# First version of a fused pre-normalised agent-attention block: five hand-synchronised instruction streams with double-buffered PSUM banks, shared SBUF regions and a per-image hardware loop

A Trainium2 kernel in raw Bass, reviewed for correctness before it was run.

## The reference

~~~python
import numpy as np
import jax
import jax.numpy as jnp
def _softmax(x, axis=-1):
    return jax.nn.softmax(x, axis=axis)
def _gelu(x):
    return jax.nn.gelu(x, approximate=True)
def _silu(x):
    return jax.nn.silu(x)
def _sigmoid(x):
    return jax.nn.sigmoid(x)
def _layernorm(x, axis=-1, eps=1e-5):
    m = jnp.mean(x, axis=axis, keepdims=True)
    v = jnp.var(x, axis=axis, keepdims=True)
    return (x - m) / jnp.sqrt(v + eps)
def _scatter_add(tgt, idx, src, axis=0):
    return tgt.at[idx].add(src)
def _segment_sum(src, seg, n):
    return jax.ops.segment_sum(src, seg, n)
kernel_name = 'mk_conv_preact_d1_conv_nchw256_dfad9e'
def setup_inputs(seed: int = 0):
    np.random.seed(seed)
    _w = jnp.asarray
    def _rec_inputs():
        import jax
        import jax.numpy as jnp
        _gk = jax.random.key(seed)
        x = -0.0002091 + 1 * jax.random.normal(jax.random.fold_in(_gk, 1), (32, 256, 56, 56), jnp.float32)
        return x
    x = _rec_inputs()
    def _L0_conv_setup():
        import jax, jax.numpy as jnp
        import numpy as np
        B, C, H, W = (32, 256, 56, 56)
        HEADS, AG, GROUPS = (8, 49, 32)
        N = H * W
        HEAD_DIM = C // HEADS
        POOL = 7
        def group_norm(x, w, b, groups=GROUPS, eps=1e-05):
            Bn, Cn, Hn, Wn = x.shape
            xg = x.reshape(Bn, groups, Cn // groups, Hn, Wn)
            m = xg.mean(axis=(2, 3, 4), keepdims=True)
            v = xg.var(axis=(2, 3, 4), keepdims=True)
            xn = ((xg - m) / jnp.sqrt(v + eps)).reshape(Bn, Cn, Hn, Wn)
            return xn * w[None, :, None, None] + b[None, :, None, None]
        def conv1x1(x, w):
            return jnp.einsum('bchw,oc->bohw', x, w)
        key = jax.random.key(seed)
        ks = jax.random.split(key, 16)
        s = 0.02
        d = {}
        d['x'] = jax.random.normal(ks[0], (B, C, H, W), jnp.float32)
        for i, p in enumerate(['q', 'k', 'v', 'p']):
            d[p + '_w'] = jax.random.normal(ks[1 + i], (C, C), jnp.float32) * s
            d[p + '_gw'] = jnp.ones((C,), jnp.float32)
            d[p + '_gb'] = jnp.zeros((C,), jnp.float32)
        d['dwc_w'] = jax.random.normal(ks[5], (C, 1, 3, 3), jnp.float32) * s
        d['dwc_b'] = jnp.zeros((C,), jnp.float32)
        d['an_bias'] = jax.random.normal(ks[6], (HEADS, AG, 7, 7), jnp.float32) * s
        d['na_bias'] = jax.random.normal(ks[7], (HEADS, AG, 7, 7), jnp.float32) * s
        d['ah_bias'] = jax.random.normal(ks[8], (1, HEADS, AG, W, 1), jnp.float32) * s
        d['aw_bias'] = jax.random.normal(ks[9], (1, HEADS, AG, 1, W), jnp.float32) * s
        d['ha_bias'] = jax.random.normal(ks[10], (1, HEADS, W, 1, AG), jnp.float32) * s
        d['wa_bias'] = jax.random.normal(ks[11], (1, HEADS, 1, W, AG), jnp.float32) * s
        return d
    _L0_conv_all = _L0_conv_setup()
    _L0_conv_in = {k: v for k, v in _L0_conv_all.items() if k in ('q_w', 'q_gw', 'q_gb', 'k_w', 'k_gw', 'k_gb', 'v_w', 'v_gw', 'v_gb', 'p_w', 'p_gw', 'p_gb', 'dwc_w', 'dwc_b', 'an_bias', 'na_bias', 'ah_bias', 'aw_bias', 'ha_bias', 'wa_bias', )}
    del _L0_conv_all
    return {
        "x": x,
        "L0_conv_q_w": _L0_conv_in["q_w"],
        "L0_conv_q_gw": _L0_conv_in["q_gw"],
        "L0_conv_q_gb": _L0_conv_in["q_gb"],
        "L0_conv_k_w": _L0_conv_in["k_w"],
        "L0_conv_k_gw": _L0_conv_in["k_gw"],
        "L0_conv_k_gb": _L0_conv_in["k_gb"],
        "L0_conv_v_w": _L0_conv_in["v_w"],
        "L0_conv_v_gw": _L0_conv_in["v_gw"],
        "L0_conv_v_gb": _L0_conv_in["v_gb"],
        "L0_conv_p_w": _L0_conv_in["p_w"],
        "L0_conv_p_gw": _L0_conv_in["p_gw"],
        "L0_conv_p_gb": _L0_conv_in["p_gb"],
        "L0_conv_dwc_w": _L0_conv_in["dwc_w"],
        "L0_conv_dwc_b": _L0_conv_in["dwc_b"],
        "L0_conv_an_bias": _L0_conv_in["an_bias"],
        "L0_conv_na_bias": _L0_conv_in["na_bias"],
        "L0_conv_ah_bias": _L0_conv_in["ah_bias"],
        "L0_conv_aw_bias": _L0_conv_in["aw_bias"],
        "L0_conv_ha_bias": _L0_conv_in["ha_bias"],
        "L0_conv_wa_bias": _L0_conv_in["wa_bias"],
    }
def reference(x, L0_conv_q_w, L0_conv_q_gw, L0_conv_q_gb, L0_conv_k_w, L0_conv_k_gw, L0_conv_k_gb, L0_conv_v_w, L0_conv_v_gw, L0_conv_v_gb, L0_conv_p_w, L0_conv_p_gw, L0_conv_p_gb, L0_conv_dwc_w, L0_conv_dwc_b, L0_conv_an_bias, L0_conv_na_bias, L0_conv_ah_bias, L0_conv_aw_bias, L0_conv_ha_bias, L0_conv_wa_bias):
    import jax
    import jax.numpy as jnp
    def _L0_conv_ref(x, q_w, q_gw, q_gb, k_w, k_gw, k_gb, v_w, v_gw, v_gb, p_w, p_gw, p_gb, dwc_w, dwc_b, an_bias, na_bias, ah_bias, aw_bias, ha_bias, wa_bias):
        import jax, jax.numpy as jnp
        import numpy as np
        B, C, H, W = (32, 256, 56, 56)
        HEADS, AG, GROUPS = (8, 49, 32)
        N = H * W
        HEAD_DIM = C // HEADS
        POOL = 7
        def group_norm(x, w, b, groups=GROUPS, eps=1e-05):
            Bn, Cn, Hn, Wn = x.shape
            xg = x.reshape(Bn, groups, Cn // groups, Hn, Wn)
            m = xg.mean(axis=(2, 3, 4), keepdims=True)
            v = xg.var(axis=(2, 3, 4), keepdims=True)
            xn = ((xg - m) / jnp.sqrt(v + eps)).reshape(Bn, Cn, Hn, Wn)
            return xn * w[None, :, None, None] + b[None, :, None, None]
        def conv1x1(x, w):
            return jnp.einsum('bchw,oc->bohw', x, w)
        scale = HEAD_DIM ** (-0.5)
        q = group_norm(conv1x1(x, q_w), q_gw, q_gb)
        k = group_norm(conv1x1(x, k_w), k_gw, k_gb)
        v = group_norm(conv1x1(x, v_w), v_gw, v_gb)
        at = q.reshape(B, C, POOL, H // POOL, POOL, W // POOL).mean(axis=(3, 5))
        at = at.reshape(B, HEADS, HEAD_DIM, AG).transpose(0, 1, 3, 2)
        qh = q.reshape(B, HEADS, HEAD_DIM, N).transpose(0, 1, 3, 2)
        kh = k.reshape(B, HEADS, HEAD_DIM, N).transpose(0, 1, 3, 2)
        vh = v.reshape(B, HEADS, HEAD_DIM, N).transpose(0, 1, 3, 2)
        pb1 = jax.image.resize(an_bias, (HEADS, AG, H, W), 'bilinear').reshape(1, HEADS, AG, N)
        pb2 = (ah_bias + aw_bias).reshape(1, HEADS, AG, N)
        agent_attn = jax.nn.softmax(jnp.einsum('bhad,bhnd->bhan', at * scale, kh) + pb1 + pb2, axis=-1)
        agent_v = jnp.einsum('bhan,bhnd->bhad', agent_attn, vh)
        ab1 = jax.image.resize(na_bias, (HEADS, AG, H, W), 'bilinear').reshape(1, HEADS, AG, N).transpose(0, 1, 3, 2)
        ab2 = (ha_bias + wa_bias).reshape(1, HEADS, N, AG)
        q_attn = jax.nn.softmax(jnp.einsum('bhnd,bhad->bhna', qh * scale, at) + ab1 + ab2, axis=-1)
        xo = jnp.einsum('bhna,bhad->bhnd', q_attn, agent_v)
        xo = xo.transpose(0, 2, 1, 3).reshape(B, N, C)
        dw = jax.lax.conv_general_dilated(v, dwc_w, (1, 1), 'SAME', feature_group_count=C, dimension_numbers=('NCHW', 'OIHW', 'NCHW')) + dwc_b[None, :, None, None]
        xo = xo + dw.transpose(0, 2, 3, 1).reshape(B, N, C)
        xo = xo.transpose(0, 2, 1).reshape(B, C, H, W)
        return group_norm(conv1x1(xo, p_w), p_gw, p_gb)
    def _gn(v, G=32, eps=1e-5):
        B_, C_, H_, W_ = v.shape
        g = v.reshape(B_, G, C_ // G, H_, W_)
        m = jnp.mean(g, axis=(2, 3, 4), keepdims=True)
        s = jnp.var(g, axis=(2, 3, 4), keepdims=True)
        return ((g - m) / jnp.sqrt(s + eps)).reshape(v.shape)
    def _ln_c(v, eps=1e-6):
        m = jnp.mean(v, axis=1, keepdims=True)
        s = jnp.var(v, axis=1, keepdims=True)
        return (v - m) / jnp.sqrt(s + eps)
    def _ln_t(v, eps=1e-5):
        m = jnp.mean(v, axis=-1, keepdims=True)
        s = jnp.var(v, axis=-1, keepdims=True)
        return (v - m) / jnp.sqrt(s + eps)
    def _to_tokens(v):
        B_, C_, H_, W_ = v.shape
        return v.reshape(B_, C_, H_ * W_).transpose(0, 2, 1)
    def _from_tokens(t, like):
        B_, C_, H_, W_ = like.shape
        return t.transpose(0, 2, 1).reshape(B_, C_, H_, W_)
    x = x + _L0_conv_ref(_gn(x), L0_conv_q_w, L0_conv_q_gw, L0_conv_q_gb, L0_conv_k_w, L0_conv_k_gw, L0_conv_k_gb, L0_conv_v_w, L0_conv_v_gw, L0_conv_v_gb, L0_conv_p_w, L0_conv_p_gw, L0_conv_p_gb, L0_conv_dwc_w, L0_conv_dwc_b, L0_conv_an_bias, L0_conv_na_bias, L0_conv_ah_bias, L0_conv_aw_bias, L0_conv_ha_bias, L0_conv_wa_bias)
    return x
_drawn_inputs = setup_inputs
def setup_inputs(seed=0):
    import zlib
    import numpy as np
    out = dict(_drawn_inputs(seed))
    spreads = {'L0_conv_q_gw': (1.0, 0.6),
     'L0_conv_q_gb': (0.0, 0.1),
     'L0_conv_k_gw': (1.0, 0.6),
     'L0_conv_k_gb': (0.0, 2.0),
     'L0_conv_v_gw': (1.0, 0.2),
     'L0_conv_v_gb': (0.0, 0.1),
     'L0_conv_p_gw': (1.0, 0.2),
     'L0_conv_p_gb': (0.0, 0.1),
     'L0_conv_dwc_b': (0.0, 0.1)}
    factors = {'L0_conv_q_w': 8.0,
     'L0_conv_an_bias': 64.0,
     'L0_conv_na_bias': 64.0,
     'L0_conv_ah_bias': 64.0,
     'L0_conv_aw_bias': 64.0,
     'L0_conv_ha_bias': 64.0,
     'L0_conv_wa_bias': 64.0}
    for name, (base, spread) in spreads.items():
        noise = np.random.default_rng([zlib.crc32(name.encode()), seed]).standard_normal(out[name].shape)
        drawn = base * np.exp(spread * noise) if base else spread * noise
        out[name] = jnp.asarray(drawn.astype(out[name].dtype))
    for name, factor in factors.items():
        out[name] = (out[name] * factor).astype(out[name].dtype)
    return out
~~~

## The kernel

A first version; none has passed the check yet.

The kernel computes the whole residual block for each image in one pass. It normalises x, runs the q, v and k projections, pools q into agents, does both softmax attentions with interpolated biases, adds the depthwise convolution, projects, normalises and adds x.
The bias tables are built once by matmul and kept in DRAM. Large SBUF regions serve several phases: `R1` holds agent scores, then query scores beside the query bias, and `R2` holds transposed v, then transposed query weights.
Within the per-image code, hand-overs between engines are counting semaphores whose targets are linear functions of the image index. The next image's x is prefetched while the current image is in its attention phase.

~~~python
from contextlib import ExitStack
import numpy as np
import concourse.bass as bass
from concourse import mybir
F32 = mybir.dt.float32
ALU = mybir.AluOpType
ACT = mybir.ActivationFunctionType
AX = mybir.AxisListType
P = 128
C = 256
HALVES = C // P
H = W = 56
N = H * W
HEADS = 8
HEAD_DIM = C // HEADS
AGENTS = 49
GRID = 7
CELL = H // GRID
PAIRS = HEADS // 2
PAIR = 2 * AGENTS
HALF_HEADS = HEADS // HALVES
HALF_AGENTS = HALF_HEADS * AGENTS
ALL_AGENTS = HEADS * AGENTS
GROUP = C // 32
SCALE = HEAD_DIM ** -0.5
EPS = 1e-5
RSQRT_GUESS = float(0x5F3759DF)
NEWTON = 3
ROWS = 8
CHUNK = ROWS * W
CHUNKS = H // ROWS
SUB = 112
SUBS = CHUNK // SUB
TILES = N // SUB
PATCHES = C // HEAD_DIM
BASIS_A = GRID * GRID + H
BASIS_B = W
GN_Q, GN_V, GN_K, GN_X, GN_P = range(5)
CV_PER = 2 * CHUNKS
CV_Q, CV_V, CV_K, CV_P = (j * CV_PER for j in range(4))
class Count:
    def __init__(self, sem, per, credit=0, unit=1):
        self.sem, self.per, self.credit, self.unit = sem, per, credit, unit
    def at(self, i, k):
        return i * (self.per * self.unit) + (k * self.unit + self.credit)
def attention_block(nc, B, a):
    ctx = ExitStack()
    with ctx:
        def sb(name, shape, dt=F32):
            return ctx.enter_context(nc.sbuf_tensor("sb_" + name, shape, dt))
        def sem(name):
            return ctx.enter_context(nc.semaphore(name))
        X = sb("x_norm", [P, HALVES, N])
        Q = sb("q", [P, HALVES, N])
        KP = sb("k_then_projection", [P, HALVES, N])
        V = sb("v_padded", [P, HALVES, (H + 2) * W])
        R1 = sb("scores", [P, 2, N])
        R2 = sb("transposed", [P, 2 * PAIRS * CHUNK])
        PT = sb("agent_weights_by_position", [P, 2, SUBS * PAIR])
        VG = sb("v_three_rows", [P, 2, PATCHES // 2, CHUNK])
        B1 = sb("agent_bias", [P, 4, CHUNK])
        Y = sb("attention_out", [P, 2, HALVES, CHUNK])
        XR = sb("x_again", [P, 2, HALVES, CHUNK])
        WT = sb("weights", [P, 4, HALVES, C])
        DW = sb("depthwise_diagonals", [P, PATCHES, 3, HEAD_DIM])
        CONST = sb("constants", [P, 2 * P + HEAD_DIM + 2 * HEAD_DIM])
        PAR = sb("params", [P, 5 * 2 * HALVES + HALVES])
        DWC = sb("depthwise_taps", [P, PATCHES * 3])
        M1 = sb("agents_for_k", [P, HALVES, HALF_AGENTS])
        M2 = sb("agents_for_q", [P, HALVES, HALF_AGENTS])
        AG = sb("pooled_q", [P, HALVES, AGENTS])
        AGV = sb("agent_v", [P, PAIRS, 2 * HEAD_DIM])
        AVS = sb("agent_v_channels", [P, PAIR])
        ST = sb("chunk_stats", [P, HALVES, CHUNKS, 6])
        MV = sb("channel_stats", [P, HALVES, 2])
        SQ = sb("squares", [P, HALVES])
        GS = sb("group_stats", [P, HALVES, 2])
        VAR = sb("group_variance", [P, HALVES])
        RS = sb("group_rsqrt", [P, HALVES])
        HALF_BITS = sb("halved_bits", [P, HALVES], mybir.dt.int32)
        MINUS_HALF = sb("minus_half_variance", [P, HALVES])
        AB = sb("scale_and_shift", [P, 5, 2, HALVES])
        MX = sb("chunk_maxima", [P, CHUNKS])
        MAX = sb("agent_maxima", [P, PAIRS])
        NM = sb("negative_maximum", [P, PAIRS])
        SUMS = sb("agent_sums", [P, PAIRS])
        QM = sb("query_maxima", [P, 2, SUBS * HEADS])
        QS = sb("query_sums", [P, 2, SUBS * HEADS])
        T1 = R1
        T2 = R1[:, 0, :].rearrange("p (s m) -> p s m", s=2)
        B2 = R1[:, 1, :].rearrange("p (s m) -> p s m", s=2)
        VT = R2[0:SUB, :].rearrange("p (n c) -> p n c", c=P)
        P2 = R2[:, :].rearrange("p (s g n) -> p s g n", s=2, g=PAIRS)
        V_IN = V[:, :, W:W + N]
        ident = CONST[:, 0:P]
        group_mean = CONST[:, P:2 * P]
        eye32 = CONST[:, 2 * P:2 * P + HEAD_DIM]
        pair_mask = CONST[:, 2 * P + HEAD_DIM:2 * P + 3 * HEAD_DIM]
        gn_par = PAR[:, 0:20].rearrange("p (n k t) -> p n k t", n=5, k=2)
        dwc_b = PAR[:, 20:22]
        CV = [ctx.enter_context(nc.psum_tensor(f"conv{j}", [P, 512], F32)) for j in range(2)]
        SC = [ctx.enter_context(nc.psum_tensor(f"score{j}", [P, 512], F32)) for j in range(2)]
        TR = [ctx.enter_context(nc.psum_tensor(f"turn{j}", [P, 512], F32)) for j in range(2)]
        YA = [ctx.enter_context(nc.psum_tensor(f"sum{j}", [P, 512], F32)) for j in range(2)]
        MISC = YA[1][:, 256:260]
        AVT = YA[1][0:PAIR, 0:P]
        b1_dram = nc.dram_tensor("agent_bias_table", [PAIRS, CHUNKS, PAIR, CHUNK], F32, kind="Internal").ap()
        b2_dram = nc.dram_tensor("query_bias_table", [CHUNKS, SUB, SUBS * ALL_AGENTS], F32, kind="Internal").ap()
        x_v = a["x"].rearrange("b (t p) n -> b p t n", p=P)
        out_v = a["out"].rearrange("b (t p) n -> b p t n", p=P)
        started = sem("started")
        s_const = sem("consts_loaded")
        s_zero = sem("zeroed")
        s_dwb = sem("depthwise_built")
        s_bmm = sem("bias_matmul")
        s_bev = sem("bias_copied")
        s_bst = sem("bias_stored")
        x_loaded = Count(sem("x_loaded"), 2 * CHUNKS, unit=16)
        gn_mv = Count(sem("gn_channel_stats_ready"), 5, 1)
        gn_mm = Count(sem("gn_group_stats_ready"), 5, 1)
        gn_read = Count(sem("gn_group_stats_read"), 5, 1)
        gn_ab = Count(sem("gn_scale_shift_ready"), 5, 1)
        x_norm = Count(sem("x_normalised"), HALVES, 0)
        v_norm = Count(sem("v_normalised"), HALVES, 0)
        cv_full = Count(sem("conv_bank_full"), 4 * CV_PER)
        cv_free = Count(sem("conv_bank_read"), 4 * CV_PER, 2)
        sc_full = Count(sem("score_bank_full"), PAIRS * CHUNKS + TILES)
        sc_free = Count(sem("score_bank_read"), PAIRS * CHUNKS + TILES, 2)
        tr_full = Count(sem("turn_bank_full"), 2 * CHUNKS + 2 * PAIRS * CHUNKS)
        tr_free = Count(sem("turn_bank_read"), 2 * CHUNKS + 2 * PAIRS * CHUNKS, 2)
        m2_ready = Count(sem("agents_for_q_ready"), 1)
        m1_ready = Count(sem("agents_for_k_ready"), 1)
        b1_loaded = [Count(sem(f"agent_bias_loaded{j}"), PAIRS * CHUNKS // 4, unit=16) for j in range(4)]
        b2_loaded = [Count(sem(f"query_bias_loaded{j}"), (CHUNKS + 1 - j) // 2, unit=16) for j in range(2)]
        nmx = Count(sem("agent_maximum_ready"), PAIRS)
        exp1 = Count(sem("agent_weights_ready"), PAIRS)
        pt_read = Count(sem("agent_weights_tile_read"), PAIRS * CHUNKS, 2)
        avs = Count(sem("agent_v_copied"), PAIRS)
        avt = Count(sem("agent_v_turned"), PAIRS)
        agv = Count(sem("agent_v_ready"), PAIRS)
        q_max = Count(sem("query_maxima_ready"), CHUNKS)
        q_sub = Count(sem("query_scores_shifted"), CHUNKS)
        q_exp = Count(sem("query_weights_ready"), CHUNKS)
        q_sum = Count(sem("query_sums_ready"), CHUNKS)
        q_mul = Count(sem("query_weights_scaled"), CHUNKS)
        dw_done = Count(sem("depthwise_done"), 2 * CHUNKS, 2)
        vg_loaded = [Count(sem(f"v_rows_loaded{j}"), CHUNKS, unit=16 * 12) for j in range(2)]
        y_full = Count(sem("attention_out_summed"), 2 * CHUNKS)
        y_free = Count(sem("attention_out_copied"), 2 * CHUNKS, 2)
        xr_loaded = [Count(sem(f"x_again_loaded{j}"), (CHUNKS + 1 - j) // 2, unit=16) for j in range(2)]
        p_affine = Count(sem("projection_normalised"), CHUNKS)
        res_done = Count(sem("residual_added"), CHUNKS, 1)
        stored = Count(sem("out_stored"), CHUNKS, unit=16)
        kp_free = Count(sem("projection_stored"), 1, 1)
        step = Count(sem("vector_step"), STEPS)
        def wait(eng, count, i, k, alone=False):
            eng.wait_ge(count.sem, count.at(i, k))
            if alone:
                eng.wait_ge(started, 1)
        block = ctx.enter_context(nc.Block())
        @block.sync
        def _(sp):
            for dst, src in ((WT[:, :, :, :], a["weights"].rearrange("p (j k o) -> p j k o", j=4, k=HALVES)),
                             (CONST[:, :], a["constants"]), (PAR[:, :], a["params"]),
                             (DWC[0:96, :], a["taps"]),
                             (Q[0:BASIS_A, 0, :], a["basis"][0:BASIS_A, :]),
                             (Q[0:BASIS_B, 1, :], a["basis"][BASIS_A:, :]),
                             (KP[0:BASIS_A, 0, 0:2 * ALL_AGENTS], a["bias_coefs"][0:BASIS_A, :]),
                             (KP[0:BASIS_B, 1, 0:2 * ALL_AGENTS], a["bias_coefs"][BASIS_A:, :])):
                sp.dma_start(dst, src).then_inc(s_const, 16)
            def load_x(i, c):
                for t in range(HALVES):
                    n = slice(c * CHUNK, (c + 1) * CHUNK)
                    sp.dma_start(X[:, t, n], x_v[i][:, t, n]).then_inc(x_loaded.sem, 16)
            for c in range(CHUNKS):
                load_x(0, c)
            sp.wait_ge(s_zero, 7)
            for p in range(PAIRS):
                sp.wait_ge(s_bev, CHUNKS * (p + 1))
                sp.dma_start(b1_dram[p].rearrange("c r n -> r c n"),
                             R1[0:PAIR, p % 2, :].rearrange("r (c n) -> r c n", c=CHUNKS)).then_inc(s_bst, 16)
            for c in range(CHUNKS):
                sp.wait_ge(s_bev, PAIRS * CHUNKS + SUBS * (c + 1))
                sp.dma_start(b2_dram[c], R2[0:SUB, (c % 2) * 1792:(c % 2) * 1792 + SUBS * ALL_AGENTS]).then_inc(s_bst, 16)
            sp.wait_ge(s_bst, 16 * (PAIRS + CHUNKS))
            def image(i, prefetch):
                def rows(c):
                    for t in range(HALVES):
                        n = 2 * c + t
                        if c == 0:
                            wait(sp, v_norm, i, t + 1, alone=True)
                        wait(sp, dw_done, i, n + 1 - 2, alone=True)
                        for s in range(3):
                            for q in range(4):
                                sp.dma_start(VG[32 * s:32 * s + 32, t, q, :],
                                             V[32 * q:32 * q + 32, t, (ROWS * c + s) * W:(ROWS * c + s) * W + CHUNK]
                                             ).then_inc(vg_loaded[t].sem, 16)
                for n in range(PAIRS * CHUNKS):
                    p, c = n // CHUNKS, n % CHUNKS
                    if n >= 4:
                        wait(sp, sc_free, i, n - 4 + 1, alone=True)
                    sp.dma_start(B1[0:PAIR, n % 4, :], b1_dram[p, c]).then_inc(b1_loaded[n % 4].sem, 16)
                    if n == 6:
                        rows(0)
                    if prefetch and n == 8:
                        wait(sp, cv_full, i, CV_P, alone=True)
                    if prefetch and 8 <= n < 8 + CHUNKS:
                        load_x(i + 1, n - 8)
                for c in range(CHUNKS):
                    if c == 0:
                        wait(sp, tr_full, i, TR_P2, alone=True)
                    if c >= 2:
                        wait(sp, sc_free, i, PAIRS * CHUNKS + SUBS * (c - 1), alone=True)
                    sp.dma_start(B2[0:SUB, c % 2, :], b2_dram[c]).then_inc(b2_loaded[c % 2].sem, 16)
                    if c:
                        rows(c)
                for c in range(CHUNKS):
                    wait(sp, res_done, i, c + 1 - 2 if c >= 2 else 0, alone=True)
                    sp.dma_start(XR[:, c % 2, :, :], x_v[i][:, :, c * CHUNK:(c + 1) * CHUNK]).then_inc(
                        xr_loaded[c % 2].sem, 16)
                    if c >= 1:
                        store(i, c - 1)
                store(i, CHUNKS - 1)
                wait(sp, stored, i, CHUNKS, alone=True)
                sp.sem_inc(kp_free.sem, 1)
            def store(i, c):
                wait(sp, res_done, i, c + 1, alone=True)
                sp.dma_start(out_v[i][:, :, c * CHUNK:(c + 1) * CHUNK], KP[:, :, c * CHUNK:(c + 1) * CHUNK]).then_inc(
                    stored.sem, 16)
            if B > 1:
                with sp.Fori(0, B - 1) as i:
                    image(i, True)
            image(B - 1, False)
        @block.gpsimd
        def _(pool):
            for s, credit in ((started, 1), (kp_free.sem, 1)):
                pool.sem_inc(s, credit)
            def norm_x(i, n):
                for t in range(HALVES):
                    if t == 0:
                        wait(pool, gn_ab, i, n, alone=True)
                    pool.tensor_scalar(X[:, t, :], X[:, t, :], AB[:, GN_X, 0, t:t + 1], AB[:, GN_X, 1, t:t + 1],
                                       ALU.mult, ALU.add).then_inc(x_norm.sem, 1)
            norm_x(0, 0)
            def image(i, prefetch):
                for t in range(HALVES):
                    if t == 0:
                        wait(pool, gn_ab, i, 1 + GN_V, alone=True)
                    v_in = V_IN[:, t, :]
                    pool.tensor_scalar(v_in, v_in, AB[:, GN_V, 0, t:t + 1], AB[:, GN_V, 1, t:t + 1],
                                       ALU.mult, ALU.add).then_inc(v_norm.sem, 1)
                def shift(c):
                    t2 = T2[0:SUB, c % 2, :].rearrange("p (m a) -> p m a", a=AGENTS)
                    wait(pool, q_max, i, c + 1)
                    pool.tensor_tensor(t2, t2, QM[0:SUB, c % 2, :].unsqueeze(2).broadcast_to([SUB, SUBS * HEADS, AGENTS]),
                                       ALU.subtract).then_inc(q_sub.sem, 1)
                def scale(c):
                    t2 = T2[0:SUB, c % 2, :].rearrange("p (m a) -> p m a", a=AGENTS)
                    wait(pool, q_sum, i, c + 1)
                    pool.tensor_tensor(t2, t2, QS[0:SUB, c % 2, :].unsqueeze(2).broadcast_to([SUB, SUBS * HEADS, AGENTS]),
                                       ALU.mult).then_inc(q_mul.sem, 1)
                shift(0)
                for c in range(CHUNKS):
                    scale(c)
                    if c + 1 < CHUNKS:
                        shift(c + 1)
                    if c == 0 and prefetch:
                        norm_x(i, 1 + GN_X)
                for c in range(CHUNKS):
                    wait(pool, p_affine, i, c + 1)
                    wait(pool, xr_loaded[c % 2], i, c // 2 + 1)
                    kp = KP[:, :, c * CHUNK:(c + 1) * CHUNK]
                    pool.tensor_tensor(kp, kp, XR[:, c % 2, :, :], ALU.add).then_inc(res_done.sem, 1)
            if B > 1:
                with pool.Fori(0, B - 1) as i:
                    image(i, True)
            image(B - 1, False)
        @block.scalar
        def _(act):
            for s, credit in ((cv_free.sem, 2), (tr_free.sem, 2), (y_free.sem, 2)):
                act.sem_inc(s, credit)
            act.wait_ge(s_zero, 7)
            for n in range(PAIRS * CHUNKS + TILES):
                act.wait_ge(s_bmm, n + 1)
                if n < PAIRS * CHUNKS:
                    p, c = n // CHUNKS, n % CHUNKS
                    if p >= 2 and c == 0:
                        act.wait_ge(s_bst, 16 * (p - 1))
                    act.copy(R1[0:PAIR, p % 2, c * CHUNK:(c + 1) * CHUNK], SC[n % 2][0:PAIR, 0:CHUNK]).then_inc(s_bev, 1)
                else:
                    c, s = (n - PAIRS * CHUNKS) // SUBS, n % SUBS
                    if c >= 2 and s == 0:
                        act.wait_ge(s_bst, 16 * (PAIRS + c - 1))
                    at = (c % 2) * 1792 + s * ALL_AGENTS
                    act.copy(R2[0:SUB, at:at + ALL_AGENTS], SC[n % 2][0:SUB, 0:ALL_AGENTS]).then_inc(s_bev, 1)
            act.wait_ge(s_bst, 16 * (PAIRS + CHUNKS))
            def image(i, prefetch):
                def conv_out(first, dst):
                    for c in range(CHUNKS):
                        for t in range(HALVES):
                            n = first + 2 * c + t
                            wait(act, cv_full, i, n + 1)
                            act.copy(dst[:, t, c * CHUNK:(c + 1) * CHUNK], CV[n % 2][:, 0:CHUNK]).then_inc(cv_free.sem, 1)
                def turned(n, dst):
                    wait(act, tr_full, i, n + 1)
                    act.copy(dst, TR[n % 2][0:dst.shape[0], 0:dst.shape[1] * dst.shape[2]].rearrange(
                        "p (u m) -> p u m", u=dst.shape[1])).then_inc(tr_free.sem, 1)
                conv_out(CV_Q, Q)
                conv_out(CV_V, V_IN)
                wait(act, kp_free, i, 0)
                conv_out(CV_K, KP)
                def vt(t):
                    if t:
                        wait(act, pt_read, i, 2 * CHUNKS)
                    for u in range(CHUNKS):
                        turned(TR_VT[t] + u, VT[:, SUBS * u:SUBS * (u + 1), :])
                def weights(p):
                    wait(act, nmx, i, p + 1)
                    act.activation(T1[0:PAIR, p % 2, :], T1[0:PAIR, p % 2, :], ACT.Exp, bias=NM[0:PAIR, p:p + 1],
                                   accum_out=SUMS[0:PAIR, p:p + 1]).then_inc(exp1.sem, 1)
                vt(0)
                weights(0)
                for p in range(PAIRS):
                    if p + 1 < PAIRS:
                        weights(p + 1)
                    for u in range(CHUNKS):
                        wait(act, pt_read, i, CHUNKS * p + u + 1 - 2)
                        turned(TR_PT[p] + u, PT[0:SUB, (CHUNKS * p + u) % 2, :].rearrange("p (u m) -> p u m", u=SUBS))
                    wait(act, pt_read, i, CHUNKS * (p + 1))
                    act.copy(AVS[:, :], YA[0][:, 0:PAIR]).then_inc(avs.sem, 1)
                    if p == 1:
                        vt(1)
                def query_weights(c):
                    wait(act, q_sub, i, c + 1)
                    act.activation(T2[0:SUB, c % 2, :], T2[0:SUB, c % 2, :], ACT.Exp).then_inc(q_exp.sem, 1)
                def projection_out(c):
                    for t in range(HALVES):
                        n = CV_P + 2 * c + t
                        wait(act, cv_full, i, n + 1)
                        act.copy(KP[:, t, c * CHUNK:(c + 1) * CHUNK], CV[n % 2][:, 0:CHUNK]).then_inc(cv_free.sem, 1)
                query_weights(0)
                for c in range(CHUNKS):
                    if c >= 2:
                        wait(act, y_full, i, 2 * (c - 1))
                    for p in range(PAIRS):
                        n = TR_P2 + PAIRS * c + p
                        wait(act, tr_full, i, n + 1)
                        act.copy(P2[0:PAIR, c % 2, p, :], TR[n % 2][0:PAIR, 0:CHUNK]).then_inc(tr_free.sem, 1)
                    for t in range(HALVES):
                        wait(act, y_full, i, 2 * c + t + 1)
                        if t == 0 and c >= 2:
                            wait(act, cv_full, i, CV_P + 2 * (c - 1))
                        act.activation(Y[:, c % 2, t, :], YA[t][:, 0:CHUNK], ACT.Identity,
                                       bias=dwc_b[:, t:t + 1]).then_inc(y_free.sem, 1)
                    if c:
                        projection_out(c - 1)
                    if c + 1 < CHUNKS:
                        query_weights(c + 1)
                projection_out(CHUNKS - 1)
                wait(act, gn_ab, i, 1 + (GN_P if prefetch else GN_X))
                for c in range(CHUNKS):
                    for t in range(HALVES):
                        kp = KP[:, t, c * CHUNK:(c + 1) * CHUNK]
                        last = act.activation(kp, kp, ACT.Identity, bias=AB[:, GN_P, 1, t:t + 1],
                                              scale=AB[:, GN_P, 0, t:t + 1])
                    last.then_inc(p_affine.sem, 1)
            if B > 1:
                with act.Fori(0, B - 1) as i:
                    image(i, True)
            image(B - 1, False)
        @block.vector
        def _(dve):
            for s, credit in ((sc_free.sem, 2), (res_done.sem, 1)):
                dve.sem_inc(s, credit)
            for n, z in enumerate((V[:, :, :], DW[:, :, :, :], M1[:, :, :], M2[:, :, :], AGV[:, :, :], VG[:, :, :, :])):
                dve.memset(z, 0.0).then_inc(s_zero, 1)
            dve.memset(R2[:, :], 0.0).then_inc(s_zero, 1)
            dve.wait_ge(s_zero, 7)
            dve.wait_ge(s_const, 16 * 8)
            for g in range(PATCHES):
                for dx in range(3):
                    last = dve.tensor_scalar(DW[0:96, g, dx, :], eye32[0:96, :], DWC[0:96, g * 3 + dx:g * 3 + dx + 1],
                                             None, ALU.mult)
            last.then_inc(s_dwb, 1)
            taken = [0]
            def chain(i, ins):
                taken[0] += 1
                ins.then_inc(step.sem, 1)
                wait(dve, step, i, taken[0], alone=True)
            def norm_coefs(i, which, k, before):
                chain(i, before)
                for t in range(HALVES):
                    last = dve.bn_aggr(MV[:, t, :], ST[:, t, :, :].rearrange("p c s -> p (c s)"))
                chain(i, last)
                chain(i, dve.tensor_tensor(SQ[:, :], MV[:, :, 0], MV[:, :, 0], ALU.mult))
                dve.tensor_tensor(MV[:, :, 1], MV[:, :, 1], SQ[:, :], ALU.add).then_inc(gn_mv.sem, 1)
                wait(dve, gn_mm, i, k, alone=True)
                chain(i, dve.tensor_copy(GS[:, :, :], MISC.rearrange("p (t k) -> p t k", t=HALVES)))
                chain(i, dve.tensor_tensor(SQ[:, :], GS[:, :, 0], GS[:, :, 0], ALU.mult))
                dve.tensor_tensor(VAR[:, :], GS[:, :, 1], SQ[:, :], ALU.subtract).then_inc(gn_read.sem, 1)
                wait(dve, gn_read, i, k, alone=True)
                chain(i, dve.tensor_scalar(VAR[:, :], VAR[:, :], 0.0, EPS, ALU.max, ALU.add))
                dve.tensor_scalar(MINUS_HALF[:, :], VAR[:, :], -0.5, None, ALU.mult)
                chain(i, dve.tensor_scalar(HALF_BITS[:, :], VAR[:, :].bitcast(mybir.dt.int32), 1, None,
                                           ALU.logical_shift_right))
                chain(i, dve.tensor_scalar(RS[:, :].bitcast(mybir.dt.int32), HALF_BITS[:, :], -1.0, RSQRT_GUESS,
                                           ALU.mult, ALU.add))
                for _ in range(NEWTON):
                    chain(i, dve.tensor_tensor(SQ[:, :], RS[:, :], RS[:, :], ALU.mult))
                    chain(i, dve.tensor_tensor(SQ[:, :], SQ[:, :], MINUS_HALF[:, :], ALU.mult))
                    chain(i, dve.scalar_tensor_tensor(out=RS[:, :], in0=SQ[:, :], scalar=1.5, in1=RS[:, :],
                                                      op0=ALU.add, op1=ALU.mult))
                if which == GN_X:
                    chain(i, dve.tensor_copy(AB[:, which, 0, :], RS[:, :]))
                else:
                    chain(i, dve.tensor_tensor(AB[:, which, 0, :], RS[:, :], gn_par[:, which, 0, :], ALU.mult))
                chain(i, dve.tensor_tensor(SQ[:, :], GS[:, :, 0], AB[:, which, 0, :], ALU.mult))
                if which == GN_X:
                    dve.tensor_scalar(AB[:, which, 1, :], SQ[:, :], -1.0, None, ALU.mult).then_inc(gn_ab.sem, 1)
                else:
                    dve.tensor_tensor(AB[:, which, 1, :], gn_par[:, which, 1, :], SQ[:, :], ALU.subtract).then_inc(
                        gn_ab.sem, 1)
            def x_stats(i, k):
                for t in range(HALVES):
                    for c in range(CHUNKS):
                        last = dve.bn_stats(ST[:, t, c, :], X[:, t, c * CHUNK:(c + 1) * CHUNK])
                return last
            def conv_stats(i, first, src):
                for c in range(CHUNKS):
                    for t in range(HALVES):
                        wait(dve, cv_free, i, first + 2 * c + t + 1)
                        last = dve.bn_stats(ST[:, t, c, :], src[:, t, c * CHUNK:(c + 1) * CHUNK])
                return last
            wait(dve, x_loaded, 0, 2 * CHUNKS)
            norm_coefs(0, GN_X, 0, x_stats(0, 0))
            first_steps = taken[0]
            def image(i, prefetch):
                taken[0] = first_steps
                norm_coefs(i, GN_Q, 1 + GN_Q, conv_stats(i, CV_Q, Q))
                wait(dve, gn_ab, i, 1 + GN_Q)
                for t in range(HALVES):
                    last = dve.tensor_scalar(Q[:, t, :], Q[:, t, :], AB[:, GN_Q, 0, t:t + 1], AB[:, GN_Q, 1, t:t + 1],
                                             ALU.mult, ALU.add)
                chain(i, last)
                for t in range(HALVES):
                    last = dve.tensor_reduce(
                        AG[:, t, :].rearrange("p (y x) -> p y x", x=GRID),
                        Q[:, t, :].rearrange("p (y r x s) -> p y x r s", y=GRID, r=CELL, x=GRID), AX.XY, ALU.add)
                chain(i, last)
                for h in range(HALF_HEADS):
                    rows = slice(HEAD_DIM * h, HEAD_DIM * (h + 1))
                    last = dve.tensor_scalar(M2[rows, :, AGENTS * h:AGENTS * (h + 1)], AG[rows, :, :],
                                             SCALE / CELL ** 2, None, ALU.mult)
                last.then_inc(m2_ready.sem, 1)
                norm_coefs(i, GN_V, 1 + GN_V, conv_stats(i, CV_V, V_IN))
                norm_coefs(i, GN_K, 1 + GN_K, conv_stats(i, CV_K, KP))
                wait(dve, gn_ab, i, 1 + GN_K)
                for t in range(HALVES):
                    last = dve.tensor_scalar(M1[:, t, :], M2[:, t, :], AB[:, GN_K, 0, t:t + 1], None, ALU.mult)
                last.then_inc(m1_ready.sem, 1)
                def agent_scores(p):
                    for c in range(CHUNKS):
                        n = CHUNKS * p + c
                        wait(dve, sc_full, i, n + 1)
                        if c == 0 and p >= 2:
                            wait(dve, pt_read, i, CHUNKS * (p - 1))
                        wait(dve, b1_loaded[n % 4], i, n // 4 + 1, alone=True)
                        last = dve.tensor_tensor_reduce(
                            T1[0:PAIR, p % 2, c * CHUNK:(c + 1) * CHUNK], SC[n % 2][0:PAIR, 0:CHUNK],
                            B1[0:PAIR, n % 4, :], 1.0, -3.0e38, ALU.add, ALU.max, MX[0:PAIR, c:c + 1])
                        last.then_inc(sc_free.sem, 1)
                    wait(dve, sc_free, i, CHUNKS * (p + 1))
                    chain(i, dve.tensor_reduce(MAX[0:PAIR, p:p + 1], MX[0:PAIR, :], AX.X, ALU.max))
                    dve.tensor_scalar(NM[0:PAIR, p:p + 1], MAX[0:PAIR, p:p + 1], -1.0, None, ALU.mult).then_inc(
                        nmx.sem, 1)
                def agent_values(p):
                    wait(dve, avt, i, p + 1)
                    chain(i, dve.reciprocal(SUMS[0:PAIR, p:p + 1], SUMS[0:PAIR, p:p + 1]))
                    at = 2 * HEAD_DIM * (p % 2)
                    dve.scalar_tensor_tensor(out=AGV[0:PAIR, p, :], in0=AVT[:, at:at + 2 * HEAD_DIM],
                                             scalar=SUMS[0:PAIR, p:p + 1], in1=pair_mask[0:PAIR, :],
                                             op0=ALU.mult, op1=ALU.mult).then_inc(agv.sem, 1)
                def query_scores(c):
                    for s in range(SUBS):
                        n = PAIRS * CHUNKS + SUBS * c + s
                        wait(dve, sc_full, i, n + 1)
                        if s == 0:
                            if c == 0:
                                wait(dve, pt_read, i, 3 * CHUNKS)
                            if c >= 2:
                                wait(dve, tr_full, i, TR_P2 + PAIRS * (c - 1))
                            wait(dve, b2_loaded[c % 2], i, c // 2 + 1)
                        m = slice(s * ALL_AGENTS, (s + 1) * ALL_AGENTS)
                        last = dve.tensor_tensor(T2[0:SUB, c % 2, m], SC[n % 2][0:SUB, 0:ALL_AGENTS],
                                                 B2[0:SUB, c % 2, m], ALU.add)
                        last.then_inc(sc_free.sem, 1)
                    wait(dve, sc_free, i, PAIRS * CHUNKS + SUBS * (c + 1))
                    dve.tensor_reduce(QM[0:SUB, c % 2, :], T2[0:SUB, c % 2, :].rearrange("p (m a) -> p m a", a=AGENTS),
                                      AX.X, ALU.max).then_inc(q_max.sem, 1)
                def query_sums(c):
                    wait(dve, q_exp, i, c + 1)
                    chain(i, dve.tensor_reduce(QS[0:SUB, c % 2, :],
                                               T2[0:SUB, c % 2, :].rearrange("p (m a) -> p m a", a=AGENTS),
                                               AX.X, ALU.add))
                    dve.reciprocal(QS[0:SUB, c % 2, :], QS[0:SUB, c % 2, :]).then_inc(q_sum.sem, 1)
                agent_scores(0)
                agent_scores(1)
                agent_scores(2)
                agent_values(0)
                agent_scores(3)
                agent_values(1)
                query_scores(0)
                agent_values(2)
                agent_values(3)
                if prefetch:
                    wait(dve, x_loaded, i + 1, 2 * CHUNKS)
                    norm_coefs(i, GN_X, 1 + GN_X, x_stats(i, 1 + GN_X))
                for c in range(CHUNKS):
                    query_sums(c)
                    if c + 1 < CHUNKS:
                        query_scores(c + 1)
                    if c:
                        for t in range(HALVES):
                            wait(dve, cv_free, i, CV_P + 2 * (c - 1) + t + 1)
                            dve.bn_stats(ST[:, t, c - 1, :], KP[:, t, (c - 1) * CHUNK:c * CHUNK])
                for t in range(HALVES):
                    wait(dve, cv_free, i, CV_P + 2 * (CHUNKS - 1) + t + 1)
                    last = dve.bn_stats(ST[:, t, CHUNKS - 1, :], KP[:, t, (CHUNKS - 1) * CHUNK:])
                norm_coefs(i, GN_P, 1 + (GN_P if prefetch else GN_X), last)
                if prefetch:
                    assert taken[0] - first_steps == STEPS, taken[0] - first_steps
            if B > 1:
                with dve.Fori(0, B - 1) as i:
                    image(i, True)
            image(B - 1, False)
        @block.tensor
        def _(pe):
            for s, credit in ((dw_done.sem, 2), (pt_read.sem, 2)):
                pe.sem_inc(s, credit)
            pe.wait_ge(s_const, 16 * 8)
            for n in range(PAIRS * CHUNKS + TILES):
                if n >= 2:
                    pe.wait_ge(s_bev, n - 1)
                if n < PAIRS * CHUNKS:
                    p, c = n // CHUNKS, n % CHUNKS
                    for half, k in ((0, BASIS_A), (1, BASIS_B)):
                        last = pe.matmul(SC[n % 2][0:PAIR, 0:CHUNK], KP[0:k, half, PAIR * p:PAIR * (p + 1)],
                                         Q[0:k, half, c * CHUNK:(c + 1) * CHUNK], start=(half == 0), stop=(half == 1))
                else:
                    u = n - PAIRS * CHUNKS
                    for half, k in ((0, BASIS_A), (1, BASIS_B)):
                        last = pe.matmul(SC[n % 2][0:SUB, 0:ALL_AGENTS], Q[0:k, half, SUB * u:SUB * (u + 1)],
                                         KP[0:k, half, ALL_AGENTS:2 * ALL_AGENTS], start=(half == 0), stop=(half == 1))
                last.then_inc(s_bmm, 1)
            def group_stats(i, k):
                wait(pe, gn_mv, i, k)
                pe.matmul(MISC, group_mean, MV[:, :, :].rearrange("p t k -> p (t k)"), start=True, stop=True).then_inc(
                    gn_mm.sem, 1)
            pe.wait_ge(s_dwb, 1)
            group_stats(0, 0)
            def image(i, prefetch):
                def conv(first, j, c, rhs, signal=None):
                    for t in range(HALVES):
                        n = first + 2 * c + t
                        wait(pe, cv_free, i, n + 1 - 2)
                        for k in range(HALVES):
                            last = pe.matmul(CV[n % 2][:, 0:CHUNK], WT[:, j, k, t * P:(t + 1) * P], rhs(c, k),
                                             start=(k == 0), stop=(k == HALVES - 1))
                        last.then_inc(cv_full.sem, 1)
                x_in = lambda c, k: X[:, k, c * CHUNK:(c + 1) * CHUNK]
                wait(pe, x_norm, i, 2)
                for c in range(CHUNKS):
                    conv(CV_Q, 0, c, x_in)
                for c in range(CHUNKS):
                    conv(CV_V, 1, c, x_in)
                    if c == 3:
                        group_stats(i, 1 + GN_Q)
                for c in range(CHUNKS):
                    conv(CV_K, 2, c, x_in)
                    if c == 3:
                        group_stats(i, 1 + GN_V)
                def turn_v(t):
                    for u in range(CHUNKS):
                        n = TR_VT[t] + u
                        wait(pe, tr_free, i, n + 1 - 2)
                        for s in range(SUBS):
                            v = V_IN[:, t, SUB * (SUBS * u + s):SUB * (SUBS * u + s + 1)]
                            last = pe.transpose(TR[n % 2][0:SUB, s * P:(s + 1) * P], v, ident)
                        last.then_inc(tr_full.sem, 1)
                wait(pe, v_norm, i, 2)
                turn_v(0)
                group_stats(i, 1 + GN_K)
                def agent_scores(p):
                    for c in range(CHUNKS):
                        n = CHUNKS * p + c
                        wait(pe, sc_free, i, n + 1 - 2)
                        pe.matmul(SC[n % 2][0:PAIR, 0:CHUNK], M1[:, p // 2, PAIR * (p % 2):PAIR * (p % 2 + 1)],
                                  KP[:, p // 2, c * CHUNK:(c + 1) * CHUNK], start=True, stop=True).then_inc(sc_full.sem, 1)
                def agent_sum(p, c):
                    wait(pe, tr_free, i, TR_PT[p] + c + 1)
                    for s in range(SUBS):
                        u = SUBS * c + s
                        last = pe.matmul(YA[0][:, 0:PAIR], VT[:, u, :],
                                         PT[0:SUB, (CHUNKS * p + c) % 2, PAIR * s:PAIR * (s + 1)],
                                         start=(u == 0), stop=(u == TILES - 1))
                    last.then_inc(pt_read.sem, 1)
                def agent_out(p):
                    wait(pe, exp1, i, p + 1)
                    if p:
                        wait(pe, avs, i, p)
                    for c in range(CHUNKS):
                        n = TR_PT[p] + c
                        wait(pe, tr_free, i, n + 1 - 2)
                        for s in range(SUBS):
                            u = SUBS * c + s
                            last = pe.transpose(TR[n % 2][0:SUB, PAIR * s:PAIR * (s + 1)],
                                                T1[0:PAIR, p % 2, SUB * u:SUB * (u + 1)], ident[0:PAIR, 0:PAIR])
                        last.then_inc(tr_full.sem, 1)
                        if c:
                            agent_sum(p, c - 1)
                    agent_sum(p, CHUNKS - 1)
                def turn_agent_v(p):
                    wait(pe, avs, i, p + 1)
                    if p:
                        wait(pe, agv, i, p)
                    pe.transpose(AVT, AVS[:, :], ident).then_inc(avt.sem, 1)
                def query_scores(c):
                    for s in range(SUBS):
                        u = SUBS * c + s
                        n = PAIRS * CHUNKS + u
                        wait(pe, sc_free, i, n + 1 - 2)
                        for t in range(HALVES):
                            last = pe.matmul(SC[n % 2][0:SUB, HALF_AGENTS * t:HALF_AGENTS * (t + 1)],
                                             Q[:, t, SUB * u:SUB * (u + 1)], M2[:, t, :], start=True, stop=True)
                        last.then_inc(sc_full.sem, 1)
                wait(pe, m1_ready, i, 1)
                agent_scores(0)
                agent_scores(1)
                agent_out(0)
                agent_scores(2)
                turn_agent_v(0)
                agent_out(1)
                turn_v(1)
                agent_scores(3)
                turn_agent_v(1)
                agent_out(2)
                query_scores(0)
                turn_agent_v(2)
                agent_out(3)
                turn_agent_v(3)
                wait(pe, agv, i, PAIRS)
                if prefetch:
                    group_stats(i, 1 + GN_X)
                    wait(pe, gn_read, i, 1 + GN_X)
                def depthwise(c, t):
                    wait(pe, vg_loaded[t], i, c + 1)
                    wait(pe, y_free, i, 2 * c + t + 1 - 2)
                    for dx, to, of in ((1, 0, 0), (0, 1, 0), (2, 0, 1)):
                        w = W if dx == 1 else W - 1
                        for q in range(4):
                            out = YA[t][32 * q:32 * (q + 1), 0:CHUNK].rearrange("p (h w) -> p h w", w=W)[:, :, to:to + w]
                            rows = VG[:, t, q, :].rearrange("p (h w) -> p h w", w=W)[:, :, of:of + w]
                            last = pe.matmul(out, DW[:, 4 * t + q, dx, :], rows, start=(dx == 1), stop=False,
                                             skip_group_check=True)
                    last.then_inc(dw_done.sem, 1)
                def turn_query(c):
                    wait(pe, q_mul, i, c + 1)
                    for p in range(PAIRS):
                        n = TR_P2 + PAIRS * c + p
                        wait(pe, tr_free, i, n + 1 - 2)
                        for s in range(SUBS):
                            m = s * ALL_AGENTS + PAIR * p
                            last = pe.transpose(TR[n % 2][0:PAIR, SUB * s:SUB * (s + 1)],
                                                T2[0:SUB, c % 2, m:m + PAIR], ident[0:SUB, 0:SUB])
                        last.then_inc(tr_full.sem, 1)
                def attend(c):
                    for t in range(HALVES):
                        wait(pe, tr_free, i, TR_P2 + PAIRS * c + 2 * t + 2)
                        for g in range(2):
                            last = pe.matmul(YA[t][64 * g:64 * (g + 1), 0:CHUNK], AGV[:, 2 * t + g, :],
                                             P2[:, c % 2, 2 * t + g, :], start=False, stop=True, skip_group_check=True)
                        last.then_inc(y_full.sem, 1)
                def project(c):
                    wait(pe, y_free, i, 2 * (c + 1))
                    conv(CV_P, 3, c, lambda c, k: Y[:, c % 2, k, :])
                for c in range(CHUNKS):
                    if c + 1 < CHUNKS:
                        query_scores(c + 1)
                    for t in range(HALVES):
                        depthwise(c, t)
                    turn_query(c)
                    attend(c)
                    if c:
                        project(c - 1)
                project(CHUNKS - 1)
                group_stats(i, 1 + (GN_P if prefetch else GN_X))
            if B > 1:
                with pe.Fori(0, B - 1) as i:
                    image(i, True)
            image(B - 1, False)
TR_VT = [0, CHUNKS + 2 * CHUNKS]
TR_PT = [CHUNKS, 2 * CHUNKS, 4 * CHUNKS, 5 * CHUNKS]
TR_P2 = 6 * CHUNKS
STEPS = 5 * (7 + 3 + 3 * NEWTON) + 2 + PAIRS * 2 + CHUNKS
def layouts(x, p):
    B = x.shape[0]
    at = lambda n: np.asarray(p[f"L0_conv_{n}"])
    by_half = lambda v: v.reshape(HALVES, P).T
    weights = np.stack([at(f"{n}_w").T.reshape(HALVES, P, C) for n in "qvkp"])
    params = [by_half(at(f"{n}_g{k}")) for n in "qvk" for k in "wb"]
    params += [np.zeros((P, 2 * HALVES), np.float32)]
    params += [by_half(at(f"p_g{k}")) for k in "wb"] + [by_half(at("dwc_b"))]
    taps = at("dwc_w").reshape(PATCHES, HEAD_DIM, 3, 3).transpose(2, 1, 0, 3)
    coefs = np.concatenate([
        np.concatenate([at("an_bias").reshape(ALL_AGENTS, GRID * GRID).T, at("ah_bias").reshape(ALL_AGENTS, H).T,
                        at("aw_bias").reshape(ALL_AGENTS, W).T]),
        np.concatenate([at("na_bias").reshape(ALL_AGENTS, GRID * GRID).T,
                        at("ha_bias").reshape(HEADS, H, AGENTS).transpose(1, 0, 2).reshape(H, ALL_AGENTS),
                        at("wa_bias").reshape(HEADS, W, AGENTS).transpose(1, 0, 2).reshape(W, ALL_AGENTS)])], axis=1)
    where = (np.arange(H) + 0.5) / CELL - 0.5
    line = np.maximum(0, 1 - np.abs(where[None, :] - np.arange(GRID)[:, None]))
    line /= line.sum(0)
    grid = np.einsum("iy,jx->ijyx", line, line).reshape(GRID * GRID, N)
    ys = np.repeat(np.eye(H), W, axis=1)
    xs = np.tile(np.eye(W), (1, H))
    same_group = np.kron(np.eye(P // GROUP), np.ones((GROUP, GROUP))) / GROUP
    heads = np.zeros((P, 2 * HEAD_DIM))
    heads[:PAIR] = np.kron(np.eye(2), np.ones((AGENTS, HEAD_DIM)))
    constants = np.concatenate([np.eye(P), same_group, np.tile(np.eye(HEAD_DIM), (P // HEAD_DIM, 1)), heads], axis=1)
    return {
        "x": np.asarray(x).reshape(B, C, N),
        "weights": np.ascontiguousarray(weights.transpose(2, 0, 1, 3).reshape(P, 4 * HALVES * C)),
        "params": np.ascontiguousarray(np.concatenate(params, axis=1)),
        "taps": np.ascontiguousarray(taps.reshape(3 * HEAD_DIM, PATCHES * 3)),
        "bias_coefs": np.ascontiguousarray(coefs),
        "basis": np.concatenate([grid, ys, xs]).astype(np.float32),
        "constants": constants.astype(np.float32),
    }
def kernel(x, **params):
    import concourse.bacc as bacc
    from concourse.bass_utils import run_bass_kernel_spmd
    B = x.shape[0]
    arrays = layouts(x, params)
    nc = bacc.Bacc("TRN2", target_bir_lowering=False, num_devices=1)
    dram = {n: nc.dram_tensor(n, v.shape, F32, kind="ExternalInput").ap() for n, v in arrays.items()}
    dram["out"] = nc.dram_tensor("out", (B, C, N), F32, kind="ExternalOutput").ap()
    attention_block(nc, B, dram)
    r = run_bass_kernel_spmd(nc, [arrays], core_ids=[0])
    return r.results[0]["out"].reshape(B, C, H, W)
~~~

## The check

The check is the build for the chip, then a run in the instruction-level simulator with its race detector on. The run must end, and the outputs must be finite and agree with the reference within bounds. The ways it can end:

A. it passes
B. a data race: two accesses to the same memory (SBUF, PSUM or DRAM) that nothing orders, a PSUM bank conflict among them
C. a semaphore race: a wait that different increments can meet, or an increment or clear that is not ordered with a wait and can change what the wait sees
D. deadlock or hang: instructions wait on each other for ever, whether the build finds the cycle, the simulator stops, or the run times out
E. NaN or inf turns up in an output or on the way
F. wrong values: finite, but they differ from the reference by more than the check allows
G. a read of memory that was never written or still holds another tile's data, or an access out of bounds
H. the build refuses the kernel: no space, an operand or instruction that the hardware rules do not allow, or a check of the builder such as low-precision accumulation
I. the chip stops the program with an error

## The review, before the run

**Highest risk: regions and banks shared across phases, together with the order in which the tensor engine issues work.**

`B2 = R1[:, 1, :]` overlays `T1` slot 1, which pairs 1 and 3 use. The sync stream therefore guards the first query-bias load with `wait(sp, tr_full, i, TR_P2, alone=True)`, where `TR_P2 = 42`. The guard is needed, because pair 3's weights must be transposed out before the load lands.

The `tr_full` increments in tensor-engine order are:
- `turn_v(0)`: 7
- `agent_out(0)`: 14
- `agent_out(1)`: 21
- `turn_v(1)`: 28
- `agent_out(2)`: 35
- `query_scores(0)`: none
- `agent_out(3)`: 42

So 42 is reachable only after `query_scores(0)` has been passed.

`query_scores(0)` issues four tiles, n = 28 to 31, into two `SC` banks. Each tile waits for `sc_free` at `n + 1 - 2` plus credit 2.
- After all 28 agent scores, `sc_free` for image 0 is 2 + 28 = 30.
- n = 28 needs 29 and passes. n = 29 needs 30 and passes. n = 30 needs 31.
- The 31st increment is the vector engine's add for query tile 0.
- That add sits behind `wait(dve, b2_loaded[c % 2], i, c // 2 + 1)`.
- `b2_loaded[0]` is incremented only by the load that sync holds behind `tr_full >= 42`.

The cycle is: tensor engine at n = 30, then the vector add, then the sync load, then `agent_out(3)`, which lies behind n = 30 in the tensor engine's own program. `tr_full` stays at 35. No credit or second bank breaks the cycle, since four tiles do not fit in two banks. It closes in the first image, for any B.

**Second suspicion: `s_bst`.** All eleven table stores share one semaphore, yet the scalar engine waits on partial counts (`16 * (p - 1)`, `16 * (PAIRS + c - 1)`). At p = 2 the wait for 16 can coincide with stores 0 and 1 both in flight. The Trainium skill's "DMA: Bandwidth & Descriptors" page says a shared semaphore may then fill from the later transfer. If the detector treats stores on one queue as unordered, it would object here, before the attention phase. The other DMA streams either have a semaphore per slot or wait for the full total.

**Checked and found safe**
- SBUF: the tensors sum to about 199,000 bytes per partition, under about 208 KiB usable. PSUM: eight one-bank tensors.
- `cv_full`/`cv_free`: 56 per image, issued and drained in the order Q, V, K, P, two banks with credit 2.
- `tr_full`/`tr_free`: 70 per image. The scalar engine's drain order matches 0, 7, 14, 21, 28, 35, 42.
- `step`: 5·19 + 2 + 8 + 7 = 112, equal to `STEPS`.
- `gn_*`: one prologue pass is the credit. The last image uses index 4 for the projection norm, which is consistent.
- `vg_loaded`: 12 × 16 per chunk. The next batch follows `dw_done`.
- `kp_free` and `res_done` have two incrementing engines, but the later increments follow the waits on the credit.
- `AVS` reuse: `turn_agent_v(p)` precedes `agent_out(p + 1)` on the tensor engine.
- `YA[1]` holds `MISC`, `AVT` and the sums in turn. `gn_read`, `agv` and `y_free` separate them.
- `T2` over `T1` slot 0 waits for `pt_read` at 21, so pair 2 is finished.
- `P2` rows 98 to 127 are finite (old v or zero) and meet zero rows of `AGV`.
- PSUM written-bits: `start=(dx == 1)` covers all 448 columns in each quadrant before the partial-width taps and `attend` accumulate.
- Numerics: the dropped k shift is constant over positions for each agent, so softmax removes it. Bilinear weights are renormalised at the edges. Three Newton steps suffice.

The place that deserves the least trust is `query_scores(0)` placed ahead of `agent_out(3)` in the tensor stream, against the sync wait on `TR_P2`.

A 1%, B 4%, C 13%, D 71%, E 1%, F 1%, G 2%, H 6%, I 1%.

Forecast: D

## The result

The version failed with a semaphore race.

~~~text
SemaphoreRace: Activation (I-1210) waits for semaphore $106 bias_stored >= 16, which can be met by SP (I-76) (incremented it to 16) and also by SP (I-78) (incremented it to 32): on hardware the wait may pass after either.
~~~

## The repair

A later version passed the same check. Against the failing version:

~~~diff
--- before.py
+++ after.py
@@ -114,7 +114,8 @@
         s_dwb = sem("depthwise_built")
         s_bmm = sem("bias_matmul")
         s_bev = sem("bias_copied")
-        s_bst = sem("bias_stored")
+        s_b1_out = [sem(f"agent_bias_stored{j}") for j in range(2)]
+        s_b2_out = [sem(f"query_bias_stored{j}") for j in range(2)]
         x_loaded = Count(sem("x_loaded"), 2 * CHUNKS, unit=16)
         gn_mv = Count(sem("gn_channel_stats_ready"), 5, 1)
         gn_mm = Count(sem("gn_group_stats_ready"), 5, 1)
@@ -157,6 +158,8 @@
             eng.wait_ge(count.sem, count.at(i, k))
             if alone:
                 eng.wait_ge(started, 1)
+        tables_stored = [(s_b1_out[j], 16 * (PAIRS // 2)) for j in range(2)]
+        tables_stored += [(s_b2_out[j], 16 * ((CHUNKS + 1 - j) // 2)) for j in range(2)]
         block = ctx.enter_context(nc.Block())
         @block.sync
         def _(sp):
@@ -178,11 +181,13 @@
             for p in range(PAIRS):
                 sp.wait_ge(s_bev, CHUNKS * (p + 1))
                 sp.dma_start(b1_dram[p].rearrange("c r n -> r c n"),
-                             R1[0:PAIR, p % 2, :].rearrange("r (c n) -> r c n", c=CHUNKS)).then_inc(s_bst, 16)
+                             R1[0:PAIR, p % 2, :].rearrange("r (c n) -> r c n", c=CHUNKS)).then_inc(s_b1_out[p % 2], 16)
             for c in range(CHUNKS):
                 sp.wait_ge(s_bev, PAIRS * CHUNKS + SUBS * (c + 1))
-                sp.dma_start(b2_dram[c], R2[0:SUB, (c % 2) * 1792:(c % 2) * 1792 + SUBS * ALL_AGENTS]).then_inc(s_bst, 16)
-            sp.wait_ge(s_bst, 16 * (PAIRS + CHUNKS))
+                sp.dma_start(b2_dram[c], R2[0:SUB, (c % 2) * 1792:(c % 2) * 1792 + SUBS * ALL_AGENTS]).then_inc(
+                    s_b2_out[c % 2], 16)
+            for s, n in tables_stored:
+                sp.wait_ge(s, n)
             def image(i, prefetch):
                 def rows(c):
                     for t in range(HALVES):
@@ -285,15 +290,16 @@
                 if n < PAIRS * CHUNKS:
                     p, c = n // CHUNKS, n % CHUNKS
                     if p >= 2 and c == 0:
-                        act.wait_ge(s_bst, 16 * (p - 1))
+                        act.wait_ge(s_b1_out[p % 2], 16 * (p // 2))
                     act.copy(R1[0:PAIR, p % 2, c * CHUNK:(c + 1) * CHUNK], SC[n % 2][0:PAIR, 0:CHUNK]).then_inc(s_bev, 1)
                 else:
                     c, s = (n - PAIRS * CHUNKS) // SUBS, n % SUBS
                     if c >= 2 and s == 0:
-                        act.wait_ge(s_bst, 16 * (PAIRS + c - 1))
+                        act.wait_ge(s_b2_out[c % 2], 16 * (c // 2))
                     at = (c % 2) * 1792 + s * ALL_AGENTS
                     act.copy(R2[0:SUB, at:at + ALL_AGENTS], SC[n % 2][0:SUB, 0:ALL_AGENTS]).then_inc(s_bev, 1)
-            act.wait_ge(s_bst, 16 * (PAIRS + CHUNKS))
+            for s, n in tables_stored:
+                act.wait_ge(s, n)
             def image(i, prefetch):
                 def conv_out(first, dst):
                     for c in range(CHUNKS):
@@ -509,8 +515,8 @@
                 agent_values(0)
                 agent_scores(3)
                 agent_values(1)
+                agent_values(2)
                 query_scores(0)
-                agent_values(2)
                 agent_values(3)
                 if prefetch:
                     wait(dve, x_loaded, i + 1, 2 * CHUNKS)
@@ -644,9 +650,9 @@
                 agent_scores(3)
                 turn_agent_v(1)
                 agent_out(2)
-                query_scores(0)
                 turn_agent_v(2)
                 agent_out(3)
+                query_scores(0)
                 turn_agent_v(3)
                 wait(pe, agv, i, PAIRS)
                 if prefetch:
~~~

## Which parts matter

Each of these was run through the same check:

- only the part of the repair at lines 512 to 650 (from `query_scores(0)`) of the failing version: failed with a semaphore race, as before
- the repair without its part at lines 512 to 650 (from `query_scores(0)`) of the failing version: deadlocked ("DeadlockException: Deadlock detected! / simulate(): machine quiescent with 29 timeline(s) still parked — deadlock: /   core 0 I-1038: parked on SemWait { wait: SyncWait { sync_type: semaphore, id: 137, ant_name: Some("query_maxima_ready"), wait_mode: sem_ge_reg, wait_value: None, wait_reg: Some("Pool_tmp_1035") }, receive_overhead_ns: 35 }")

## Why

**The fault.** All eleven table stores increment one semaphore, `s_bst = sem("bias_stored")`. The scalar engine waits on that semaphore for partial totals: `act.wait_ge(s_bst, 16 * (p - 1))` and `act.wait_ge(s_bst, 16 * (PAIRS + c - 1))`.

**How the message arises.** The Activation wait for 16 can only be the one at p = 2, c = 0. The others ask for 32, for 80 to 144, or for 176.

- Before that wait the scalar engine has issued 14 copies, so `s_bev` can reach 14 and no more.
- Sync issues store p after `sp.wait_ge(s_bev, CHUNKS * (p + 1))`, which is 7 for store 0 and 14 for store 1. Both may be in flight at the wait.
- Store 2 needs `s_bev` at 21, and those copies lie behind the wait.

The two increments named, to 16 and to 32, are therefore those of stores 0 and 1. The wait is meant to protect `R1[0:PAIR, 0, :]`, which store 0 reads. Nothing in a shared count says which store supplied the 16.

The later waits have the same shape. At p = 3 the wait is 32 while three stores may count. At c = 2 it is 80 while six may count. The tool printed only the first of these.

**What removes it.** `s_b1_out` and `s_b2_out` give each buffer slot its own semaphore. At p = 2 the wait is `s_b1_out[0] >= 16`. Only stores 0 and 2 use that semaphore, and store 2 cannot be issued until the wait has passed, so only store 0 can meet it.

For the query tables, c = 4 waits for 32 on `s_b2_out[0]`. Only stores 0 and 2 can have counted there, since store 4 comes later. This is a cure: each wait can now be met only once the transfer that reads the slot being rewritten has finished. The full-total waits were already unambiguous (11 × 16 = 176). They became `tables_stored` (32, 32, 64, 48) only because the semaphore was split.

**The other part of the repair.** Moving `query_scores(0)` has nothing to do with this message: with that part alone the check failed "with a semaphore race, as before". It answers a second fault that the first one hid. The repair without it deadlocked, with a Pool wait on `query_maxima_ready` among 29 parked timelines.

The code gives this cycle:

- **Tensor engine.** `query_scores(0)` precedes `agent_out(3)`. Its third tile, n = 30, needs `sc_free` at 31, and after 28 agent scores it stands at 30.
- **Vector engine.** The increment to 31 follows the add of the first query tile. That add comes after the wait for `b2_loaded[0]`.
- **Sync.** The load that raises `b2_loaded[0]` comes after the wait for `tr_full` at `TR_P2` = 42.
- **Back to the tensor engine.** `tr_full` goes from 35 to 42 only in `agent_out(3)`, after n = 30.

So the tensor engine waits for the vector engine, which waits for sync, which waits for a later tensor instruction. Placing `query_scores(0)` after `agent_out(3)` removes the cycle.

**Not settled.** The printed deadlock text names one waiter, downstream of this cycle; the rest of the cycle is read from the code. Whether the vector engine's `agent_values(2)` also had to move is not run. By the code, its old place would not block the new tensor order.

## On a chip

It could do harm on a chip: the Trainium skill's "DMA: Bandwidth & Descriptors" page says that two DMAs in flight on one semaphore can fill each other's count, and reports stale data seen on trn2 from this. By its rule a 98-row store uses 14 engines and the sequencer posts the other 2 increments at once, so with store 1 issued the wait for 16 can pass when 12 of store 0's 14 engines are done, and pair 2's copies may overwrite rows that store 0 has yet to read into `b1_dram[0]`. How often the timing allows it is not shown.

## The review in hindsight

The review named the cause and chose another letter. Its second suspicion states the fault exactly: "At p = 2 the wait for 16 can coincide with stores 0 and 1 both in flight."

What went wrong is the weight given to "If the detector treats stores on one queue as unordered, it would object here, before the attention phase." The condition was left open and C was given 13%. The page cited just before it settles the condition for hardware: completion is not FIFO per issuing engine, and two transfers on one queue are not ordered. What remained was whether the checker follows the hardware, and the check has a race detector on.

The order of the two faults was also readable. The bias-table loop runs on the scalar engine before `image()`, and the deadlock needs the attention phase of the first image. Once the prologue wait was seen to be ambiguous, program order put it ahead of the deadlock in a run whose detector objects to it.

The deadlock analysis itself stands up. The repair without its part from line 512 deadlocked, and that part moves the very call the review trusted least. The review found both faults and ranked the later one first.

## What to carry to other kernels

Where several DMA transfers increment one semaphore, list for each wait which transfers can have been issued by then. If their total exceeds the waited value and no wait holds the issue of one behind the completion of another, the count does not say which one has finished, even on one queue. Consider one semaphore per buffer slot, or a wait for the full total, and make the same list again for each new wait. When two faults are found, place them in program order before saying which shows first: here repairing either one alone still failed the check.
